# A change to a kernel

A Trainium2 kernel in raw Bass. Each change is traced through the code before it is run; then its result is given, and at the end why.

## The inputs

From the reference program:

~~~python
kernel_name = 'mk_hybrid_d1_jaxref_r8_883c7c'
~~~

The reference program's inputs, by name, type and shape:

~~~text
L0_attn_a_x: float32 [1, 2048, 128]
L0_attn_a_Wq: float32 [128, 128]
L0_attn_a_Wk: float32 [128, 128]
L0_attn_a_Wv: float32 [128, 128]
L0_attn_a_Wo: float32 [128, 128]
L0_attn_a_delta: float32 [128]
L0_attn_a_G1: float32 [128, 64]
L0_attn_a_G2: float32 [64, 128]
L0_attn_a_norm_w: float32 [128]
L0_attn_b_W_q: float32 [128, 128]
L0_attn_b_W_k: float32 [128, 128]
L0_attn_b_W_v: float32 [128, 128]
L0_attn_b_W_b: float32 [128, 4]
L0_attn_b_conv_w_q: float32 [128, 4]
L0_attn_b_conv_w_k: float32 [128, 4]
L0_attn_b_conv_w_v: float32 [128, 4]
L0_attn_b_fir_short_w: float32 [4, 32, 3]
L0_attn_b_fir_long_w: float32 [4, 32, 31]
L0_attn_b_W_fuse1: float32 [512, 256]
L0_attn_b_b_fuse1: float32 [256]
L0_attn_b_W_fuse2: float32 [256, 16]
L0_attn_b_b_fuse2: float32 [16]
L0_attn_b_others_log_tau: float32 [4]
L0_attn_b_norm_w: float32 [32]
L0_attn_b_W_o: float32 [128, 128]
L0_ffn_Wr: float32 [128, 16]
L0_ffn_br: float32 [16]
L0_ffn_W1: float32 [16, 128, 256]
L0_ffn_b1: float32 [16, 256]
L0_ffn_W2: float32 [16, 256, 128]
L0_ffn_b2: float32 [16, 128]
~~~

## The kernel

This version passes the check below. Parts that the changes do not touch are left out, as marked.

~~~python
from contextlib import ExitStack
import concourse.bass as bass
from concourse import mybir
ALU = mybir.AluOpType
ACT = mybir.ActivationFunctionType
AX = mybir.AxisListType.X
F32 = mybir.dt.float32
BF16 = mybir.dt.bfloat16
I32 = mybir.dt.int32
U32 = mybir.dt.uint32
P = 128
NT = 4
N = NT * P
CH = 32
NC = N // CH
LN_EPS = 1e-5
MAX_DECAY = 20.0
Z_MIN = -40.0
EXP_MIN = -80.0
def hybrid_kernel(nc, x, wq, wk, wv, wo, delta, g1, g2, norm_w, bwq, bwk, bwv, bwb, cwq, cwk, cwv, fir_s, fir_l,
                  wf1, bf1, wf2, bf2, log_tau, bnorm_w, bwo, wr, br, w1, b1, w2, b2, out):
    T = x.shape[1]
    NB = T // N
    E, _, HID = w1.shape
    HH = HID // P
    AH, AD = 2, 64
    BH, BD = 4, 32
    CAT = 3 * P
    TAPS = cwq.shape[1]
    HALO = TAPS - 1
    FS, FL = fir_s.shape[2], fir_l.shape[2]
    VHALO = FL - 1
    ctx = ExitStack()
    with ctx:
        def sb(name, shape, dt=F32):
            return ctx.enter_context(nc.sbuf_tensor(name, shape, dt))
        def sem(name):
            return ctx.enter_context(nc.semaphore(name))
        turn_sems = []
        def tsem(*names):
            made = [sem(n) for n in names]
            turn_sems.extend(made)
            return made
        bank = [ctx.enter_context(nc.psum_tensor(f"bank{i}", [P, 512], F32)) for i in range(8)]
        FH, FY = bank[0:2], bank[2]
        M0, M1, M2, M3 = M = bank[3:7]
        STATE = bank[7]
        X = sb("X", [P, T // P, P])
# ... lines 49 to 55 left out
        WC = sb("WC", [P, TAPS, CAT])
# ... lines 57 to 61 left out
        W1h, W1l = sb("W1h", [P, E, HID], BF16), sb("W1l", [P, E, HID], BF16)
# ... lines 63 to 71 left out
        ones = sb("ones", [1, P])
# ... lines 73 to 78 left out
        upneg, upinc = sb("upneg", [P, NT, P]), sb("upinc", [P, NT, P])
        same = sb("same", [P, P])
        lev = sb("lev", [P, 4, P])
        lev0 = sb("lev0", [P, P])
        zeros = sb("zeros", [P, P])
        class Norm:
            def __init__(self, s):
                self.st, self.mv = sb(f"st_{s}", [P, NT, 6]), sb(f"mv_{s}", [P, NT, 2])
                self.var, self.rstd = sb(f"var_{s}", [P, NT]), sb(f"rstd_{s}", [P, NT])
                self.xn = sb(f"xn_{s}", [P, NT, P])
                self.var_ready, self.rstd_ready, self.xn_ready = tsem(f"{s}_var", f"{s}_rstd", f"{s}_xn")
        fn, mn = Norm("moe"), Norm("mixer")
        xTf = sb("xTf", [P, N])
        xT = sb("xT", [P, HALO + N])
        scratch = sb("scratch", [P, 19 * 1024])
        used = [0]
        def cut(shape):
            n = 1
            for d in shape[1:]:
                n *= d
            v = scratch[:, used[0]:used[0] + n]
            used[0] += n
            names = "abc"[:len(shape) - 1]
            if len(names) > 1:
                v = v.rearrange(f"p ({' '.join(names)}) -> p {' '.join(names)}",
                                **{k: d for k, d in zip(names[1:], shape[2:])})
            return v
# ... lines 106 to 115 left out
        KV = cut([P, 4, NT, AD])
        AT = sb("AT", [P, AH, NT, P])
        SA = sb("SA", [P, NC + 1, AD])
# ... lines 119 to 128 left out
        comb, comb2 = sb("comb", [P, NT, E]), sb("comb2", [P, NT, E])
        cT = sb("cT", [E, N])
        h = sb("h", [P, 2, HH, N])
        W1f = h[:, :, :, :].rearrange("p a m n -> p (a m n)").rearrange("p (e n) -> p e n", n=HID)
        EH = E // 2
        used[0] = 0
        QB = CAT + BH
        thB = cut([P, NT, QB])
# ... lines 137 to 140 left out
        VK = cut([P, NT, BH, 2 * BD])
# ... lines 142 to 144 left out
        BA = cut([P, BH, NT, P])
        LT = cut([P, BH, NT, P])
# ... lines 147 to 150 left out
        used[0] = mark
        fsT, flT = cut([P, NT, P]), cut([P, NT, P])
        TT = sb("TT", [P, BH, NT, P])
        U, Wt = cut([P, NT, P]), cut([P, NT, P])
        wT = cut([P, N])
        ua = cut([P, NT, P])
        Sbd = sb("Sbd", [P, P])
# ... lines 158 to 165 left out
        m1_, m2_, m3_, m4_ = (BA[:, i, :, :] for i in range(4))
        assert used[0] <= scratch.shape[1]
        l_x, l_a, l_b, l_small, l_w1, l_w2 = (sem(n) for n in ("l_x", "l_a", "l_b", "l_small", "l_w1", "l_w2"))
        const_steps, consts, w1_split = sem("const_steps"), sem("consts"), sem("w1_split")
        s_rawT, s_rawTs, s_tap, s_tapT, s_tapS, s_b1T, s_itau = (
            sem(n) for n in ("s_rawT", "s_rawTs", "s_tap", "s_tapT", "s_tapS", "s_b1T", "s_itau"))
        zeroed, s_state0 = sem("zeroed"), sem("s_state0")
        stored, arrive, go = sem("stored"), sem("arrive"), (sem("go_even"), sem("go_odd"))
        vstep, mixer_done, moe_done, rms_var, rms_r = tsem("vector_steps", "mixer_done", "moe_done", "rms_var", "rms_r")
        f_xT, f_xTs, f_xl, f_lg, f_gap, f_th, f_comb, f_cT, f_cTs, f_b2, f_b2s, f_up, f_h, f_dn, f_acc = tsem(
            "f_xT", "f_xTs", "f_xl", "f_lg", "f_gap", "f_th", "f_comb", "f_cT", "f_cTs", "f_b2", "f_b2s", "f_up", "f_h",
            "f_dn", "f_acc")
        m_xT, m_xTs = tsem("m_xT", "m_xTs")
        a_proj, a_gate, a_g1s, a_vs, a_z, a_th, a_e, a_lnf, a_zl, a_k, a_q = tsem(
            "a_proj", "a_gate", "a_g1s", "a_vs", "a_z", "a_th", "a_e", "a_lnf", "a_zl", "a_k", "a_q")
        a_H, a_DT, a_D8, a_D16, a_D32, a_exps, a_q8, a_qk, a_ki = tsem(
# ... lines 182 to 201 left out
        def flat(t):
            return t[:, :, :].rearrange("p t d -> p (t d)")
        def tile(t, i):
            return t[:, i * P:(i + 1) * P]
        def heads(t):
            return t[:, :, :].rearrange("p t (h d) -> p (t h) d", d=BD)
        def spread(ap, n):
            return ap.unsqueeze(2).broadcast_to([P, ap.shape[1], n])
        x_dram = x[0].rearrange("(t p) d -> p t d", p=P)
        out_dram = out[0].rearrange("(t p) d -> p t d", p=P)
        MOE_STEPS = 5 + 4 * E + 2
        INV = 4 * BH + 2
        FIR_AT = 6
        GLA_PACE = [1, 1, 2, 4, 4, 6, 4, 4, 4, 4, 5, 5, 5, 4, 4, 4]
        DELTA_PACE = [1, 1, 2, 2, 2, 2, 3] + [1] * 4 + [1] * INV + [1, 1] + [1, 0] * NC + [1, 1, 1, 1, 1, 1, 1, 1, 1, 1]
        for pace in (GLA_PACE, DELTA_PACE):
            over = sum(pace) - (MOE_STEPS - 1)
            while over > 0:
                k = max(j for j in range(len(pace)) if pace[j])
                pace[k] -= 1
                over -= 1
        def turn(moe, gla, delta):
            mixer, pace = (gla, GLA_PACE) if gla else (delta, DELTA_PACE if delta else [])
            if moe:
                next(moe)
            for count in pace:
                next(mixer)
                for _ in range(count if moe else 0):
                    next(moe)
            for _ in range(MOE_STEPS - 1 - sum(pace) if moe else 0):
                next(moe)
            for rest in (moe, mixer):
                assert rest is None or next(rest, True), "steps left over"
        def turn_over(eng, parity):
            eng.drain().then_inc(arrive, 1)
            eng.wait_ge(go[parity], 1)
            eng.drain()
        def all_turns(eng, moe, gla, delta):
            turn(None, gla(0), None)
            turn_over(eng, 0)
            turn(moe(0), gla(1), None)
            turn_over(eng, 1)
            with eng.Fori(0, NB - 2) as i:
                turn(moe(i + 1), None, delta(i))
                turn_over(eng, 0)
                turn(moe(i), gla(i + 2), None)
                turn_over(eng, 1)
            turn(moe(NB - 1), None, delta(NB - 2))
            turn_over(eng, 0)
            turn(moe(NB - 2), None, delta(NB - 1))
            turn_over(eng, 1)
            turn(moe(NB - 1), None, None)
            eng.drain().then_inc(arrive, 1)
        block = ctx.enter_context(nc.Block())
        @block.sync
        def _(sp):
            sp.dma_start(X[:, :, :], x_dram).then_inc(l_x, 16)
            for t, src in ((Wq, wq), (Wk, wk), (Wv, wv), (Wo, wo), (G1, g1), (G2, g2)):
                sp.dma_start(t[:, :], src).then_inc(l_a, 16)
            col = "(p a) -> p a"
            sp.dma_start(deltac[:, :], delta.rearrange(col, a=1)).then_inc(l_a, 16)
            sp.dma_start(normc[:, :], norm_w.rearrange(col, a=1)).then_inc(l_a, 16)
            for i, (w, c) in enumerate(((bwq, cwq), (bwk, cwk), (bwv, cwv))):
                sp.dma_start(Wraw[:, i, :], w).then_inc(l_b, 16)
                sp.dma_start(cw[:, i, :], c).then_inc(l_b, 16)
            sp.dma_start(Wr[:, :], wr).then_inc(l_small, 16)
            sp.dma_start(brow[:, :], br.rearrange("(a n) -> a n", a=1)).then_inc(l_small, 16)
            sp.dma_start(b1rows[:, :], b1.rearrange("e (m h) -> (e m) h", h=P)).then_inc(l_small, 16)
            sp.dma_start(b2r[:, :], b2).then_inc(l_small, 16)
            sp.dma_start(bWb[:, :], bwb).then_inc(l_small, 16)
            sp.dma_start(bWo[:, :], bwo).then_inc(l_small, 16)
            sp.dma_start(firs[:, :], fir_s.rearrange("h d k -> (h d) k")).then_inc(l_small, 16)
            sp.dma_start(firl[:, :], fir_l.rearrange("h d k -> (h d) k")).then_inc(l_small, 16)
            sp.dma_start(Wf1[:, :, :], wf1.rearrange("(k p) n -> p k n", p=P)).then_inc(l_small, 16)
            sp.dma_start(Wf2[:, :, :], wf2.rearrange("(k p) n -> p k n", p=P)).then_inc(l_small, 16)
            for m in range(HH):
                sp.dma_start(bf1c[:, m:m + 1], bf1[m * P:(m + 1) * P].rearrange(col, a=1)).then_inc(l_small, 16)
            sp.dma_start(bf2row[:, :], bf2.rearrange("(a n) -> a n", a=1)).then_inc(l_small, 16)
            for i in range(BH):
                sp.dma_start(bnormc[i * BD:(i + 1) * BD, :], bnorm_w.rearrange(col, a=1)).then_inc(l_small, 16)
            sp.dma_start(itau[:, :], log_tau.rearrange("(a n) -> a n", a=1).broadcast_to([P, BH])).then_inc(l_small, 16)
            for i in range(2):
                if i:
                    sp.wait_ge(w1_split, i)
                sp.dma_start(W1f[:, :, :], w1[i * EH:(i + 1) * EH].rearrange("e d h -> d e h")).then_inc(l_w1, 16)
            def clear(parity):
                sp.wait_ge(arrive, 4)
                for first, count in turn_ranges:
                    sp.sem_clear(range(first, first + count))
                sp.sem_clear(arrive)
                sp.sem_clear(go[1 - parity])
                sp.sem_inc(go[parity], 1)
            def store(b):
                sp.wait_ge(moe_done, 1)
                sp.dma_start(out_dram[:, bass.ds(b * NT, NT), :], X[:, bass.ds(b * NT, NT), :]).then_inc(stored, 16)
            clear(0)
            clear(1)
            with sp.Fori(0, NB - 2) as i:
                clear(0)
                store(i)
                clear(1)
            clear(0)
            store(NB - 2)
            clear(1)
            store(NB - 1)
            sp.wait_ge(stored, 16 * NB)
        N_SMALL = 10 + HH + 1 + BH + 1
        @block.gpsimd
        def _(pool):
            steps = [0]
            def done(ins):
                steps[0] += 1
                ins.then_inc(const_steps, 1)
                pool.wait_ge(const_steps, steps[0])
            def keep(t, pattern, base, cm, fill=0.0, op=ALU.is_ge):
                done(pool.affine_select(out=t, in_=t, compare_op=op, fill=fill, base=base, pattern=pattern,
                                        channel_multiplier=cm))
            done(pool.memset(mhalf[:, :], -0.5))
            done(pool.memset(ones[:, :], 1.0))
            done(pool.memset(zeros[:, :], 0.0))
            done(pool.memset(ident[:, :], 0.0))
            keep(ident[:, :], [[-1, P]], 0, 1, 1.0, ALU.not_equal)
            done(pool.iota(iota_e[:, :].bitcast(I32), pattern=[[1, E]], base=0, channel_multiplier=0))
            done(pool.tensor_copy(iota_e[:, :], iota_e[:, :].bitcast(I32)))
            done(pool.memset(scan_on[:, :], 1.0))
            done(pool.memset(scan_on[:, :].rearrange("p (c i) -> p c i", i=CH)[:, :, 0:1], 0.0))
# ... lines 328 to 332 left out
                k = P // w
                keep(m[:, :, :], [[0, NT], [-w, k], [0, w // 2]], 0, 1)
                keep(m[:, :, :], [[0, NT], [w, k], [0, w // 2]], w // 2 - 1, -1)
            for m, v, s in ((upneg, -1.0, -1), (upinc, 1.0, 0)):
                done(pool.memset(m[:, :, :], v))
                keep(m[:, :, :], [[0, NT], [1, P]], s, -1)
                keep(m[:, :, :], [[0, NT], [-CH, P // CH], [0, CH]], 0, 1)
            done(pool.memset(same[:, :], 1.0))
            keep(same[:, :], [[-CH, P // CH], [0, CH]], 0, 1)
            keep(same[:, :], [[CH, P // CH], [0, CH]], CH - 1, -1)
            done(pool.memset(lev[:, :, :], 0.0))
            done(pool.memset(lev0[:, :], 0.0))
            for l in range(4):
                w = 4 << l
                left = lev[:, l, :].rearrange("p (k i) -> p k i", i=w)[:, :, 0:w // 2]
                done(pool.memset(left, 1.0))
                keep(left, [[-w, P // w], [0, w // 2]], -(w // 2), 1)
                keep(left, [[w, P // w], [0, w // 2]], w - 1, -1)
            right = lev0[:, :].rearrange("p (k i) -> p k i", i=2)[:, :, 1:2]
            done(pool.memset(right, 1.0))
            keep(right, [[-2, P // 2], [0, 1]], 0, 1)
            keep(right, [[2, P // 2], [0, 1]], 0, -1)
            pool.nop().then_inc(consts, 1)
            for i in range(2):
                half = slice(i * EH, (i + 1) * EH)
                pool.wait_ge(l_w1, 16 * (i + 1))
                done(pool.tensor_copy(W1h[:, half, :], W1f[:, :, :]))
                pool.tensor_tensor(W1l[:, half, :], W1f[:, :, :], W1h[:, half, :], ALU.subtract).then_inc(w1_split, 1)
            def power(out_, in_, n, waits, done_sem, value=1):
                pool.wait_ge(waits, value)
                pool.tensor_tensor(out_, in_, mhalf[:, 0:n], ALU.pow).then_inc(done_sem, 1)
            def norm(m):
                power(m.rstd[:, :], m.var[:, :], NT, m.var_ready, m.rstd_ready)
            def moe(b):
                norm(fn)
                for _ in range(MOE_STEPS):
                    yield
            def gla(b):
                norm(mn)
                for _ in range(len(GLA_PACE) - 1):
                    yield
                pool.wait_ge(a_k, 1)
                pool.wait_ge(a_q, 1)
                pool.wait_ge(a_exps, 2)
                pool.tensor_tensor(ki[:, :], ks[:, :], Et[:, :], ALU.mult).then_inc(a_ki, 1)
                pool.tensor_tensor(qi[:, :], qs[:, :], Ei[:, :], ALU.mult).then_inc(a_ki, 1)
                power(ssr[:, 0:8], ss[:, 0:8], 8, rms_var, rms_r)
                yield
            def delta(b):
                norm(mn)
                for _ in range(len(DELTA_PACE) - 1):
                    yield
                pool.tensor_copy(TT[:, :, :, :].rearrange("p h t i -> p (h t) i"),
                                 ident[:, :].unsqueeze(1).broadcast_to([P, BH * NT, P])).then_inc(b_ident, 1)
                power(ssr[:, 0:32], ss[:, 0:32], 32, b_ss, b_rn)
                pool.wait_ge(b_trs, 1)
                taps = [("odd", flB, firl, FL, i) for i in range(1, FL, 2)]
                for i in range(FS):
                    taps.insert(2 * i, ("short", fs, firs, FS, i))
                begun = []
                for k, (name, dst, w, n, i) in enumerate(taps):
                    src = vT[:, VHALO - (n - 1) + i:VHALO - (n - 1) + i + N]
                    if k > 1:
                        pool.wait_ge(pstep, 2 * k - 2)
                    if name in begun:
                        pool.tensor_scalar(tap[:, k % 2, :], src, w[:, i:i + 1], None, ALU.mult).then_inc(pstep, 1)
                        pool.wait_ge(pstep, 2 * k + 1)
                        pool.tensor_tensor(dst, dst, tap[:, k % 2, :], ALU.add).then_inc(pstep, 1)
                    else:
                        pool.tensor_scalar(dst, src, w[:, i:i + 1], None, ALU.mult).then_inc(pstep, 2)
                        begun.append(name)
                pool.wait_ge(pstep, 2 * len(taps))
                pool.drain().then_inc(b_fs, 1)
                power(ssr[:, 0:16], ss[:, 0:16], 16, rms_var, rms_r)
                yield
            all_turns(pool, moe, gla, delta)
        @block.scalar
        def _(act):
            for e0 in range(0, E, 4):
                act.dma_start(W2[:, e0:e0 + 4, :, :].rearrange("p e m n -> p (e m) n"),
                              w2[e0:e0 + 4].rearrange("e (m p) n -> p (e m) n", p=P)).then_inc(l_w2, 16)
            act.wait_ge(l_small, 16 * N_SMALL)
            act.activation(itau[:, :], itau[:, :], ACT.Exp, scale=-1.0).then_inc(s_itau, 1)
            act.wait_ge(s_rawT, 1)
            act.copy(WrawT[:, :, :].rearrange("p i d -> p (i d)"), M1[:, 0:3 * P]).then_inc(s_rawTs, 1)
            act.wait_ge(s_b1T, 1)
            act.copy(b1c[:, :], M3[:, 0:E * HH]).then_inc(s_rawTs, 1)
            for i in range(TAPS):
                act.wait_ge(s_tapT, i + 1)
                act.copy(WC[:, i, :], M2[:, 0:CAT]).then_inc(s_tapS, 1)
            def moe(b):
                yield
                act.wait_ge(f_xT, 1)
                act.copy(xTf[:, :], FH[0][:, :]).then_inc(f_xTs, 1)
                act.copy(xh[:, :], FH[0][:, :]).then_inc(f_xTs, 1)
                yield
                yield
                yield
                act.wait_ge(f_gap, 1)
                act.activation(th[:, :], gap[:, :], ACT.Tanh, scale=0.5).then_inc(f_th, 1)
                yield
                for e in range(E + 1):
                    if e < E:
                        for m in range(HH):
                            act.wait_ge(f_up, HH * e + m + 1)
                            if e >= 2 and m == 0:
                                act.wait_ge(f_dn, e - 1)
                            act.activation(h[:, e % 2, m, :], FH[m][:, :], ACT.Gelu,
                                           bias=b1c[:, e * HH + m:e * HH + m + 1]).then_inc(f_h, 1)
                            yield
                    if e == 1:
                        act.wait_ge(f_cT, 1)
                        act.copy(cT[:, :], FY[0:E, :]).then_inc(f_cTs, 1)
                        yield
                    if e:
                        yield
                        yield
                yield
            def norm_T():
                yield
                act.wait_ge(m_xT, 1)
                act.copy(xT[:, HALO:HALO + N], M0[:, :]).then_inc(m_xTs, 1)
            def gla(b):
                yield from norm_T()
                yield
                act.wait_ge(a_proj, 1)
                act.activation(thq[:, :], M1[:, :], ACT.Tanh, scale=0.5).then_inc(a_th, 1)
                act.wait_ge(a_proj, 3)
                act.copy(flat(va), M3[:, :]).then_inc(a_vs, 1)
                act.wait_ge(a_proj, 4)
                act.copy(g1T[:, :], M0[0:AD, :]).then_inc(a_g1s, 1)
                yield
                act.wait_ge(a_gate, 1)
                act.activation(flat(sg), M3[:, :], ACT.Tanh, scale=0.5).then_inc(a_th, 1)
                yield
                act.preload_act_table_set("natural_log_exp_and_others")
                act.wait_ge(a_z, 1)
                act.activation(ez[:, :], z[:, :], ACT.Exp, scale=-1.0).then_inc(a_e, 1)
                act.wait_ge(a_e, 1)
                act.activation(lnf[:, :], ez[:, :], ACT.Ln, bias=1.0).then_inc(a_lnf, 1)
                act.wait_ge(a_zl, 1)
                act.activation(ks[:, :], zl[:, :], ACT.Exp, scale=-1.0).then_inc(a_k, 1)
                act.wait_ge(a_H, 1)
                act.activation(Ei[:, :], H[:, :], ACT.Exp, scale=-1.0).then_inc(a_exps, 1)
                act.wait_ge(a_DT, 1)
                act.activation(Et[:, :], DT[:, :], ACT.Exp, scale=-1.0).then_inc(a_exps, 1)
                act.activation(Fd[:, :], H[:, CH - 1:N:CH], ACT.Exp, scale=-1.0).then_inc(a_exps, 1)
                act.wait_ge(a_D8, 1)
                act.activation(E8q[:, :], D8[:, :], ACT.Exp, scale=-1.0).then_inc(a_exps, 1)
                act.activation(E8k[:, :], D8[:, :], ACT.Exp).then_inc(a_exps, 1)
                act.wait_ge(a_D16, 2)
                act.activation(E16[:, :], D16[:, :], ACT.Exp, scale=-1.0).then_inc(a_exps, 1)
                act.wait_ge(a_D32, 2)
                act.activation(E32[:, :], D32[:, :], ACT.Exp, scale=-1.0).then_inc(a_exps, 1)
                yield
                yield
                yield
                yield
                act.wait_ge(a_kiT, 1)
                act.copy(flat(kt), M1[:, :]).then_inc(a_kts, 1)
                yield
                for c, bk in enumerate((M0, M2, M3, M1)):
                    act.wait_ge(a_KV, c + 1)
                    act.copy(KV[:, c, :, :].rearrange("p t d -> p (t d)"), bk[:, 0:NT * AD]).then_inc(a_KVs, 1)
                yield
                yield
                yield
                yield
                act.wait_ge(a_og, 1)
                act.activation(flat(osq), flat(og), ACT.Square).then_inc(a_osq, 1)
                yield
                act.wait_ge(a_oT, 1)
                act.activation(oT[:, :], M1[:, :], ACT.Copy, scale=normc[:, :]).then_inc(a_oTs, 1)
                yield
                yield
            def delta(b):
                yield from norm_T()
                yield
                for t in range(NT):
                    act.wait_ge(b_conv, t + 1)
                    act.activation(thB[:, t, :], M[(t + 1) % 4][:, 0:QB], ACT.Tanh, scale=0.5).then_inc(b_th, 1)
                    if t % 2:
                        yield
                act.copy(xT[:, 0:HALO], xT[:, N:N + HALO]).then_inc(b_halo, 1)
                act.wait_ge(b_s2, NT)
                act.activation(s2q[:, :, :], s2[:, :, 0:2 * P], ACT.Square).then_inc(b_sq, 1)
# ... lines 519 to 576 left out
                act.activation(oT[:, :], M1[:, :], ACT.Copy, scale=bnormc[:, :]).then_inc(b_oTs, 1)
                yield
                yield
            all_turns(act, moe, gla, delta)
        @block.tensor
        def _(pe):
            pe.wait_ge(consts, 1)
            pe.wait_ge(l_b, 16 * 6)
            for i in range(3):
# ... lines 586 to 602 left out
            def turn_tiles(dst, src, sig):
                for t in range(NT):
                    mm = pe.transpose(tile(dst, t), src[:, t, :], ident[:, :])
                mm.then_inc(sig, 1)
            xTn = xT[:, HALO:HALO + N]
            def moe(b):
                yield
                pe.wait_ge(fn.xn_ready, 1)
                turn_tiles(FH[0], fn.xn, f_xT)
                yield
                pe.wait_ge(f_xTs, 1)
                for t in range(NT):
                    o = FY[:, t * E:(t + 1) * E]
                    pe.matmul(o, tile(xTf, t), Wr[:, :], start=True, stop=False)
                    mm = pe.matmul(o, ones[:, :], brow[:, :], start=False, stop=True)
                mm.then_inc(f_lg, 1)
                yield
                yield
                yield
                pe.wait_ge(f_xTs, 2)
                pe.wait_ge(f_xl, 1)
                pe.wait_ge(w1_split, 2)
                pe.wait_ge(l_w2, 64)
                for e in range(E + 1):
                    if e < E:
                        for m in range(HH):
                            if e:
                                pe.wait_ge(f_h, HH * (e - 1) + m + 1)
                            o, c = FH[m][:, :], slice(m * P, (m + 1) * P)
                            pe.matmul(o, W1h[:, e, c], xh[:, :], start=True, stop=False)
                            pe.matmul(o, W1h[:, e, c], xl[:, :], start=False, stop=False)
                            pe.matmul(o, W1l[:, e, c], xh[:, :], start=False, stop=True).then_inc(f_up, 1)
                            yield
                    if e == 1:
                        pe.wait_ge(f_comb, 1)
                        for t in range(NT):
                            mm = pe.transpose(FY[0:E, t * P:(t + 1) * P], comb[:, t, :], ident[:, :])
                        mm.then_inc(f_cT, 1)
                        pe.wait_ge(f_cTs, 1)
                        for t in range(NT):
                            mm = pe.matmul(tile(FY, t), tile(cT, t), b2r[:, :], start=True, stop=True)
                        mm.then_inc(f_b2, 1)
                        yield
                    if e:
                        d = e - 1
                        pe.wait_ge(f_h, HH * e)
                        if d:
                            pe.wait_ge(f_acc, d)
                        else:
                            pe.wait_ge(f_b2s, 1)
                        for t in range(NT):
                            for m in range(HH):
                                mm = pe.matmul(tile(FY, t), tile(h[:, d % 2, m, :], t), W2[:, d, m, :],
                                               start=m == 0, stop=m == HH - 1)
                            if t == NT - 1:
                                mm.then_inc(f_dn, 1)
                            if t % 2:
                                yield
                yield
            def norm_T():
                yield
                pe.wait_ge(mn.xn_ready, 1)
                turn_tiles(M0, mn.xn, m_xT)
            def gla(b):
                yield from norm_T()
                yield
                pe.wait_ge(m_xTs, 1)
                pe.matmul(M1[:, :], Wq[:, :], xTn, start=True, stop=True).then_inc(a_proj, 1)
                pe.matmul(M2[:, :], Wk[:, :], xTn, start=True, stop=True).then_inc(a_proj, 1)
                for t in range(NT):
# ... lines 673 to 742 left out
                mm.then_inc(a_out, 1)
                yield
            def delta(b):
                yield from norm_T()
                yield
                pe.wait_ge(m_xTs, 1)
                for t in range(NT):
                    o = M[(t + 1) % 4]
                    for i in range(TAPS):
# ... lines 752 to 819 left out
                def hidden(k, m, src):
                    return pe.matmul((M3, M0)[m][:, :], Wf1[:, k, m * P:(m + 1) * P], src, start=k == 0, stop=k == 3)
# ... lines 822 to 877 left out
                    mm = pe.matmul(tile(M2, t), tile(oT, t), bWo[:, :], start=True, stop=True)
                mm.then_inc(b_out, 1)
                yield
            all_turns(pe, moe, gla, delta)
        @block.vector
        def _(dve):
            dve.memset(AT[:, :, :, :], 0.0)
# ... lines 885 to 895 left out
                ins.then_inc(s_tap, 1)
            dve.wait_ge(l_x, 16)
            dve.wait_ge(l_a, 16 * 8)
            dve.wait_ge(consts, 1)
            dve.wait_ge(l_small, 16 * N_SMALL)
            dve.wait_ge(s_itau, 1)
            dve.wait_ge(s_state0, 1)
            steps = [0]
            def step(ins):
                steps[0] += 1
                ins.then_inc(vstep, 1)
                return steps[0]
            def settle(k=None):
                dve.wait_ge(vstep, steps[0] if k is None else k)
            def xt(b, t):
                return X[:, bass.ds(b * NT + t, 1), :].rearrange("p a d -> p (a d)")
            def xblock(b):
                return X[:, bass.ds(b * NT, NT), :].rearrange("p t d -> p (t d)")
            def layer_norm(m, b):
                for t in range(NT):
                    step(dve.bn_stats(m.st[:, t, :], xt(b, t)))
                settle()
                for t in range(NT):
                    step(dve.bn_aggr(m.mv[:, t, :], m.st[:, t, :]))
                settle()
                dve.tensor_scalar(m.var[:, :], m.mv[:, :, 1], LN_EPS, None, ALU.add).then_inc(m.var_ready, 1)
                yield
                dve.wait_ge(m.rstd_ready, 1)
                for t in range(NT):
                    ins = dve.tensor_scalar(m.xn[:, t, :], xt(b, t), m.mv[:, t, 0:1], m.rstd[:, t:t + 1], ALU.subtract,
                                            ALU.mult)
                ins.then_inc(m.xn_ready, 1)
            def residual(sig, bk, b):
                dve.wait_ge(sig, 1)
                dve.tensor_tensor(xblock(b), xblock(b), bk[:, :], ALU.add).then_inc(mixer_done, 1)
            def rms_stats(width, sq):
# ... lines 932 to 941 left out
            def moe(b):
                steps[0] = 0
                yield from layer_norm(fn, b)
                yield
                dve.wait_ge(f_xTs, 2)
                dve.tensor_tensor(xl[:, :], FH[0][:, :], xh[:, :], ALU.subtract).then_inc(f_xl, 1)
                dve.wait_ge(fn.xn_ready, 1)
                step(dve.tensor_tensor(flat(acc), xblock(b), flat(fn.xn), ALU.add))
                yield
                dve.wait_ge(f_lg, 1)
                step(dve.tensor_copy(lg[:, :, :].rearrange("p t e -> p (t e)"), FY[:, 0:NT * E]))
                settle()
                for t in range(NT):
                    step(dve.max(top[:, t, :], lg[:, t, :]))
                settle()
                for t in range(NT):
                    step(dve.max_index(topi[:, t, :], top[:, t, :], lg[:, t, :]))
                dve.tensor_tensor(gap[:, :], top[:, :, 0], top[:, :, 1], ALU.subtract).then_inc(f_gap, 1)
                settle()
                step(dve.tensor_copy(topf[:, :, :], topi[:, :, :]))
                yield
                dve.wait_ge(f_th, 1)
                step(dve.tensor_scalar(wa[:, :], th[:, :], 0.5, 0.5, ALU.mult, ALU.add))
                step(dve.tensor_scalar(wb[:, :], th[:, :], -0.5, 0.5, ALU.mult, ALU.add))
                settle()
                for t in range(NT):
                    step(dve.tensor_scalar(comb[:, t, :], iota_e[:, :], topf[:, t, 0:1], wa[:, t:t + 1],
                                           ALU.is_equal, ALU.mult))
                    step(dve.tensor_scalar(comb2[:, t, :], iota_e[:, :], topf[:, t, 1:2], wb[:, t:t + 1],
                                           ALU.is_equal, ALU.mult))
                settle()
                dve.tensor_tensor(comb[:, :, :], comb[:, :, :], comb2[:, :, :], ALU.add).then_inc(f_comb, 1)
                dve.wait_ge(f_comb, 1)
                yield
                for e in range(E + 1):
                    if e > 1:
                        expert(b, e - 2)
                    if e < E:
                        yield
                        yield
                    if e == 1:
                        dve.wait_ge(f_b2, 1)
                        dve.tensor_tensor(flat(acc), flat(acc), FY[:, :], ALU.add).then_inc(f_b2s, 1)
                        yield
                    if e:
                        yield
                        yield
                expert(b, E - 1)
                yield
            def expert(b, d):
# ... lines 992 to 996 left out
                for t in range(NT):
                    ins = dve.scalar_tensor_tensor(acc[:, t, :] if d < E - 1 else xt(b, t), tile(FY, t),
                                                   comb[:, t, d:d + 1], acc[:, t, :], ALU.mult, ALU.add)
                ins.then_inc(f_acc if d < E - 1 else moe_done, 1)
            def gla(b):
                yield from layer_norm(mn, b)
                yield
                dve.wait_ge(a_proj, 2)
                dve.tensor_scalar(z[:, :], M2[:, :], deltac[:, :], Z_MIN, ALU.add, ALU.max).then_inc(a_z, 1)
                dve.wait_ge(a_th, 1)
                step(dve.tensor_scalar(thq[:, :], thq[:, :], 0.5, 0.5, ALU.mult, ALU.add))
# ... lines 1008 to 1024 left out
                HC = H[:, :].rearrange("p (k i) -> p k i", i=CH)
# ... lines 1026 to 1090 left out
                residual(a_out, M3, b)
                yield
            def delta(b):
                yield from layer_norm(mn, b)
                yield
                for t in range(NT):
                    dve.wait_ge(b_th, t + 1)
                    dve.scalar_tensor_tensor(s2[:, t, :], thB[:, t, 0:CAT], 1.0, M[(t + 1) % 4][:, 0:CAT], ALU.add,
# ... lines 1099 to 1236 left out
                yield
                residual(b_out, M2, b)
                yield
            all_turns(dve, moe, gla, delta)
_INS = ['L0_attn_a_x', 'L0_attn_a_Wq', 'L0_attn_a_Wk', 'L0_attn_a_Wv', 'L0_attn_a_Wo', 'L0_attn_a_delta', 'L0_attn_a_G1',
        'L0_attn_a_G2', 'L0_attn_a_norm_w', 'L0_attn_b_W_q', 'L0_attn_b_W_k', 'L0_attn_b_W_v', 'L0_attn_b_W_b',
        'L0_attn_b_conv_w_q', 'L0_attn_b_conv_w_k', 'L0_attn_b_conv_w_v', 'L0_attn_b_fir_short_w', 'L0_attn_b_fir_long_w',
        'L0_attn_b_W_fuse1', 'L0_attn_b_b_fuse1', 'L0_attn_b_W_fuse2', 'L0_attn_b_b_fuse2', 'L0_attn_b_others_log_tau',
        'L0_attn_b_norm_w', 'L0_attn_b_W_o', 'L0_ffn_Wr', 'L0_ffn_br', 'L0_ffn_W1', 'L0_ffn_b1', 'L0_ffn_W2', 'L0_ffn_b2']
def kernel(**inputs):
# ... lines 1247 to 1252 left out
    for name in _INS:
        a = _np.ascontiguousarray(inputs[name])
        arrays[f"in_{name}"] = a
        args.append(nc.dram_tensor(f"in_{name}", a.shape, _mybir.dt.from_np(a.dtype), kind="ExternalInput").ap())
    shape = inputs['L0_attn_a_x'].shape
    args.append(nc.dram_tensor("out_0", shape, _mybir.dt.float32, kind="ExternalOutput").ap())
# ... lines 1259 to 1262 left out
~~~

## The check

Each version is built for the chip and then run in the instruction-level simulator with its race detector on. The run must end, and the outputs must be finite and agree with the reference within bounds. A version can fail by a data race, a semaphore race, a deadlock, NaN or inf, wrong values, a read of memory that it has not written, or a refusal by the build. The simulator fills memory that was never written with NaN and refuses most reads of bytes that still belong to an earlier tile. The race detector takes semaphore waits and drains, with what follows from them, as order. Queue order serves between TensorE's matmuls and transposes, except in the row-tile case below; on another engine it does not order a compute instruction's write after an earlier compute instruction's read, whatever the distance. It also counts as data races, when nothing orders them, two engines on one PSUM bank and 32-partition quadrant, reads included; two matmuls from different row tiles of one tiling mode into one bank and quadrant; and two Pool instructions in which different Q7 cores both read or both write the same 16 partitions, the cores being counted from each operand's start partition. A wait on an engine's compute instruction covers its earlier compute instructions. Most reads of SBUF or PSUM bytes last written under another tensor's name are refused, padding included.

## Change 1, to the kernel above

~~~diff
--- before.py
+++ after.py
@@ -129,8 +129,6 @@
         comb, comb2 = sb("comb", [P, NT, E]), sb("comb2", [P, NT, E])
         cT = sb("cT", [E, N])
         h = sb("h", [P, 2, HH, N])
-        W1f = h[:, :, :, :].rearrange("p a m n -> p (a m n)").rearrange("p (e n) -> p e n", n=HID)
-        EH = E // 2
         used[0] = 0
         QB = CAT + BH
         thB = cut([P, NT, QB])
@@ -151,6 +149,9 @@
         used[0] = mark
         fsT, flT = cut([P, NT, P]), cut([P, NT, P])
         TT = sb("TT", [P, BH, NT, P])
+        EH = E // 2
+        W1f = [h[:, :, :, :].rearrange("p a m n -> p (a m n)").rearrange("p (e n) -> p e n", n=HID),
+               TT[:, :, :, :].rearrange("p a m n -> p (a m n)").rearrange("p (e n) -> p e n", n=HID)]
         U, Wt = cut([P, NT, P]), cut([P, NT, P])
         wT = cut([P, N])
         ua = cut([P, NT, P])
@@ -166,7 +167,7 @@
         m1_, m2_, m3_, m4_ = (BA[:, i, :, :] for i in range(4))
         assert used[0] <= scratch.shape[1]
         l_x, l_a, l_b, l_small, l_w1, l_w2 = (sem(n) for n in ("l_x", "l_a", "l_b", "l_small", "l_w1", "l_w2"))
-        const_steps, consts, w1_split = sem("const_steps"), sem("consts"), sem("w1_split")
+        const_steps, consts, w1_high, w1_split = (sem(n) for n in ("const_steps", "consts", "w1_high", "w1_split"))
         s_rawT, s_rawTs, s_tap, s_tapT, s_tapS, s_b1T, s_itau = (
             sem(n) for n in ("s_rawT", "s_rawTs", "s_tap", "s_tapT", "s_tapS", "s_b1T", "s_itau"))
         zeroed, s_state0 = sem("zeroed"), sem("s_state0")
@@ -175,7 +176,7 @@
         f_xT, f_xTs, f_xl, f_lg, f_gap, f_th, f_comb, f_cT, f_cTs, f_b2, f_b2s, f_up, f_h, f_dn, f_acc = tsem(
             "f_xT", "f_xTs", "f_xl", "f_lg", "f_gap", "f_th", "f_comb", "f_cT", "f_cTs", "f_b2", "f_b2s", "f_up", "f_h",
             "f_dn", "f_acc")
-        m_xT, m_xTs = tsem("m_xT", "m_xTs")
+        m_xT, = tsem("m_xT")
         a_proj, a_gate, a_g1s, a_vs, a_z, a_th, a_e, a_lnf, a_zl, a_k, a_q = tsem(
             "a_proj", "a_gate", "a_g1s", "a_vs", "a_z", "a_th", "a_e", "a_lnf", "a_zl", "a_k", "a_q")
         a_H, a_DT, a_D8, a_D16, a_D32, a_exps, a_q8, a_qk, a_ki = tsem(
@@ -212,45 +213,48 @@
         MOE_STEPS = 5 + 4 * E + 2
         INV = 4 * BH + 2
         FIR_AT = 6
-        GLA_PACE = [1, 1, 2, 4, 4, 6, 4, 4, 4, 4, 5, 5, 5, 4, 4, 4]
-        DELTA_PACE = [1, 1, 2, 2, 2, 2, 3] + [1] * 4 + [1] * INV + [1, 1] + [1, 0] * NC + [1, 1, 1, 1, 1, 1, 1, 1, 1, 1]
-        for pace in (GLA_PACE, DELTA_PACE):
-            over = sum(pace) - (MOE_STEPS - 1)
-            while over > 0:
-                k = max(j for j in range(len(pace)) if pace[j])
-                pace[k] -= 1
-                over -= 1
-        def turn(moe, gla, delta):
-            mixer, pace = (gla, GLA_PACE) if gla else (delta, DELTA_PACE if delta else [])
-            if moe:
-                next(moe)
+        GLA_PACE = [1, 1, 6, 5, 5, 5, 5, 5, 5, 4, 5, 4, 5, 4]
+        DELTA_PACE = [2, 2, 3, 2, 3] + [1] * 4 + [1] * INV + [1, 1] + [1, 0] * NC + [2, 2, 2, 2, 2, 1, 1, 1, 1, 1]
+        def turn(moe, mixer, pace, norm, late=False):
+            left = MOE_STEPS if moe else 0
+            def moe_steps(count):
+                nonlocal left
+                for _ in range(min(count, left)):
+                    next(moe)
+                    left -= 1
+            moe_steps(1)
             for count in pace:
                 next(mixer)
-                for _ in range(count if moe else 0):
-                    next(moe)
-            for _ in range(MOE_STEPS - 1 - sum(pace) if moe else 0):
-                next(moe)
-            for rest in (moe, mixer):
+                moe_steps(count)
+            if late:
+                moe_steps(left)
+            for _ in range(2 if norm else 0):
+                next(norm)
+                moe_steps(1)
+            moe_steps(left)
+            for rest in (moe, mixer, norm):
                 assert rest is None or next(rest, True), "steps left over"
         def turn_over(eng, parity):
             eng.drain().then_inc(arrive, 1)
             eng.wait_ge(go[parity], 1)
             eng.drain()
-        def all_turns(eng, moe, gla, delta):
-            turn(None, gla(0), None)
+        def all_turns(eng, moe, gla, delta, norm):
+            turn(None, None, [], norm(0))
             turn_over(eng, 0)
-            turn(moe(0), gla(1), None)
+            turn(None, gla(0, True), GLA_PACE, norm(1))
             turn_over(eng, 1)
+            turn(moe(0), gla(1), GLA_PACE, norm(0, True), late=True)
+            turn_over(eng, 0)
             with eng.Fori(0, NB - 2) as i:
-                turn(moe(i + 1), None, delta(i))
+                turn(moe(i + 1), delta(i), DELTA_PACE, norm(i + 2))
+                turn_over(eng, 1)
+                turn(moe(i), gla(i + 2), GLA_PACE, norm(i + 1))
                 turn_over(eng, 0)
-                turn(moe(i), gla(i + 2), None)
-                turn_over(eng, 1)
-            turn(moe(NB - 1), None, delta(NB - 2))
+            turn(moe(NB - 1), delta(NB - 2), DELTA_PACE, norm(NB - 1, True), late=True)
+            turn_over(eng, 1)
+            turn(moe(NB - 2), delta(NB - 1), DELTA_PACE, None)
             turn_over(eng, 0)
-            turn(moe(NB - 2), None, delta(NB - 1))
-            turn_over(eng, 1)
-            turn(moe(NB - 1), None, None)
+            turn(moe(NB - 1), None, [], None)
             eng.drain().then_inc(arrive, 1)
         block = ctx.enter_context(nc.Block())
         @block.sync
@@ -281,9 +285,7 @@
                 sp.dma_start(bnormc[i * BD:(i + 1) * BD, :], bnorm_w.rearrange(col, a=1)).then_inc(l_small, 16)
             sp.dma_start(itau[:, :], log_tau.rearrange("(a n) -> a n", a=1).broadcast_to([P, BH])).then_inc(l_small, 16)
             for i in range(2):
-                if i:
-                    sp.wait_ge(w1_split, i)
-                sp.dma_start(W1f[:, :, :], w1[i * EH:(i + 1) * EH].rearrange("e d h -> d e h")).then_inc(l_w1, 16)
+                sp.dma_start(W1f[i], w1[i * EH:(i + 1) * EH].rearrange("e d h -> d e h")).then_inc(l_w1, 16)
             def clear(parity):
                 sp.wait_ge(arrive, 4)
                 for first, count in turn_ranges:
@@ -294,15 +296,15 @@
             def store(b):
                 sp.wait_ge(moe_done, 1)
                 sp.dma_start(out_dram[:, bass.ds(b * NT, NT), :], X[:, bass.ds(b * NT, NT), :]).then_inc(stored, 16)
+            for parity in (0, 1, 0):
+                clear(parity)
+            with sp.Fori(0, NB - 2) as i:
+                clear(1)
+                store(i)
+                clear(0)
+            clear(1)
+            store(NB - 2)
             clear(0)
-            clear(1)
-            with sp.Fori(0, NB - 2) as i:
-                clear(0)
-                store(i)
-                clear(1)
-            clear(0)
-            store(NB - 2)
-            clear(1)
             store(NB - 1)
             sp.wait_ge(stored, 16 * NB)
         N_SMALL = 10 + HH + 1 + BH + 1
@@ -317,10 +319,11 @@
                 done(pool.affine_select(out=t, in_=t, compare_op=op, fill=fill, base=base, pattern=pattern,
                                         channel_multiplier=cm))
             done(pool.memset(mhalf[:, :], -0.5))
-            done(pool.memset(ones[:, :], 1.0))
-            done(pool.memset(zeros[:, :], 0.0))
             done(pool.memset(ident[:, :], 0.0))
             keep(ident[:, :], [[-1, P]], 0, 1, 1.0, ALU.not_equal)
+            done(pool.memset(zeros[:, :], 0.0))
+            done(pool.memset(ones[:, :], 1.0))
+            pool.nop().then_inc(consts, 1)
             done(pool.iota(iota_e[:, :].bitcast(I32), pattern=[[1, E]], base=0, channel_multiplier=0))
             done(pool.tensor_copy(iota_e[:, :], iota_e[:, :].bitcast(I32)))
             done(pool.memset(scan_on[:, :], 1.0))
@@ -333,42 +336,49 @@
                 k = P // w
                 keep(m[:, :, :], [[0, NT], [-w, k], [0, w // 2]], 0, 1)
                 keep(m[:, :, :], [[0, NT], [w, k], [0, w // 2]], w // 2 - 1, -1)
-            for m, v, s in ((upneg, -1.0, -1), (upinc, 1.0, 0)):
-                done(pool.memset(m[:, :, :], v))
-                keep(m[:, :, :], [[0, NT], [1, P]], s, -1)
-                keep(m[:, :, :], [[0, NT], [-CH, P // CH], [0, CH]], 0, 1)
-            done(pool.memset(same[:, :], 1.0))
-            keep(same[:, :], [[-CH, P // CH], [0, CH]], 0, 1)
-            keep(same[:, :], [[CH, P // CH], [0, CH]], CH - 1, -1)
-            done(pool.memset(lev[:, :, :], 0.0))
-            done(pool.memset(lev0[:, :], 0.0))
-            for l in range(4):
-                w = 4 << l
-                left = lev[:, l, :].rearrange("p (k i) -> p k i", i=w)[:, :, 0:w // 2]
-                done(pool.memset(left, 1.0))
-                keep(left, [[-w, P // w], [0, w // 2]], -(w // 2), 1)
-                keep(left, [[w, P // w], [0, w // 2]], w - 1, -1)
-            right = lev0[:, :].rearrange("p (k i) -> p k i", i=2)[:, :, 1:2]
-            done(pool.memset(right, 1.0))
-            keep(right, [[-2, P // 2], [0, 1]], 0, 1)
-            keep(right, [[2, P // 2], [0, 1]], 0, -1)
             pool.nop().then_inc(consts, 1)
-            for i in range(2):
-                half = slice(i * EH, (i + 1) * EH)
-                pool.wait_ge(l_w1, 16 * (i + 1))
-                done(pool.tensor_copy(W1h[:, half, :], W1f[:, :, :]))
-                pool.tensor_tensor(W1l[:, half, :], W1f[:, :, :], W1h[:, half, :], ALU.subtract).then_inc(w1_split, 1)
+            def delta_constants():
+                for m, v, s in ((upneg, -1.0, -1), (upinc, 1.0, 0)):
+                    done(pool.memset(m[:, :, :], v))
+                    keep(m[:, :, :], [[0, NT], [1, P]], s, -1)
+                    keep(m[:, :, :], [[0, NT], [-CH, P // CH], [0, CH]], 0, 1)
+                done(pool.memset(same[:, :], 1.0))
+                keep(same[:, :], [[-CH, P // CH], [0, CH]], 0, 1)
+                keep(same[:, :], [[CH, P // CH], [0, CH]], CH - 1, -1)
+                done(pool.memset(lev[:, :, :], 0.0))
+                done(pool.memset(lev0[:, :], 0.0))
+                for l in range(4):
+                    w = 4 << l
+                    left = lev[:, l, :].rearrange("p (k i) -> p k i", i=w)[:, :, 0:w // 2]
+                    done(pool.memset(left, 1.0))
+                    keep(left, [[-w, P // w], [0, w // 2]], -(w // 2), 1)
+                    keep(left, [[w, P // w], [0, w // 2]], w - 1, -1)
+                right = lev0[:, :].rearrange("p (k i) -> p k i", i=2)[:, :, 1:2]
+                done(pool.memset(right, 1.0))
+                keep(right, [[-2, P // 2], [0, 1]], 0, 1)
+                keep(right, [[2, P // 2], [0, 1]], 0, -1)
+                pool.nop().then_inc(consts, 1)
+            def w1_small():
+                for i in range(2):
+                    pool.wait_ge(w1_high, i + 1)
+                    pool.tensor_tensor(W1l[:, i * EH:(i + 1) * EH, :], W1f[i], W1h[:, i * EH:(i + 1) * EH, :],
+                                       ALU.subtract).then_inc(w1_split, 1)
             def power(out_, in_, n, waits, done_sem, value=1):
                 pool.wait_ge(waits, value)
                 pool.tensor_tensor(out_, in_, mhalf[:, 0:n], ALU.pow).then_inc(done_sem, 1)
-            def norm(m):
+            def rstd(m):
                 power(m.rstd[:, :], m.var[:, :], NT, m.var_ready, m.rstd_ready)
+            def norm(b, late=False):
+                rstd(mn)
+                yield
+                yield
             def moe(b):
-                norm(fn)
+                rstd(fn)
                 for _ in range(MOE_STEPS):
                     yield
-            def gla(b):
-                norm(mn)
+            def gla(b, first=False):
+                if first:
+                    delta_constants()
                 for _ in range(len(GLA_PACE) - 1):
                     yield
                 pool.wait_ge(a_k, 1)
@@ -376,10 +386,11 @@
                 pool.wait_ge(a_exps, 2)
                 pool.tensor_tensor(ki[:, :], ks[:, :], Et[:, :], ALU.mult).then_inc(a_ki, 1)
                 pool.tensor_tensor(qi[:, :], qs[:, :], Ei[:, :], ALU.mult).then_inc(a_ki, 1)
+                if first:
+                    w1_small()
                 power(ssr[:, 0:8], ss[:, 0:8], 8, rms_var, rms_r)
                 yield
             def delta(b):
-                norm(mn)
                 for _ in range(len(DELTA_PACE) - 1):
                     yield
                 pool.tensor_copy(TT[:, :, :, :].rearrange("p h t i -> p (h t) i"),
@@ -405,7 +416,7 @@
                 pool.drain().then_inc(b_fs, 1)
                 power(ssr[:, 0:16], ss[:, 0:16], 16, rms_var, rms_r)
                 yield
-            all_turns(pool, moe, gla, delta)
+            all_turns(pool, moe, gla, delta, norm)
         @block.scalar
         def _(act):
             for e0 in range(0, E, 4):
@@ -420,6 +431,10 @@
             for i in range(TAPS):
                 act.wait_ge(s_tapT, i + 1)
                 act.copy(WC[:, i, :], M2[:, 0:CAT]).then_inc(s_tapS, 1)
+            def w1_large():
+                act.wait_ge(l_w1, 32)
+                for i in range(2):
+                    act.copy(W1h[:, i * EH:(i + 1) * EH, :], W1f[i]).then_inc(w1_high, 1)
             def moe(b):
                 yield
                 act.wait_ge(f_xT, 1)
@@ -448,13 +463,12 @@
                         yield
                         yield
                 yield
-            def norm_T():
+            def norm(b, late=False):
                 yield
                 act.wait_ge(m_xT, 1)
-                act.copy(xT[:, HALO:HALO + N], M0[:, :]).then_inc(m_xTs, 1)
-            def gla(b):
-                yield from norm_T()
-                yield
+                act.copy(xT[:, HALO:HALO + N], M0[:, :])
+                yield
+            def gla(b, first=False):
                 act.wait_ge(a_proj, 1)
                 act.activation(thq[:, :], M1[:, :], ACT.Tanh, scale=0.5).then_inc(a_th, 1)
                 act.wait_ge(a_proj, 3)
@@ -484,6 +498,8 @@
                 act.activation(E16[:, :], D16[:, :], ACT.Exp, scale=-1.0).then_inc(a_exps, 1)
                 act.wait_ge(a_D32, 2)
                 act.activation(E32[:, :], D32[:, :], ACT.Exp, scale=-1.0).then_inc(a_exps, 1)
+                if first:
+                    w1_large()
                 yield
                 yield
                 yield
@@ -506,8 +522,6 @@
                 yield
                 yield
             def delta(b):
-                yield from norm_T()
-                yield
                 for t in range(NT):
                     act.wait_ge(b_conv, t + 1)
                     act.activation(thB[:, t, :], M[(t + 1) % 4][:, 0:QB], ACT.Tanh, scale=0.5).then_inc(b_th, 1)
@@ -577,7 +591,7 @@
                 act.activation(oT[:, :], M1[:, :], ACT.Copy, scale=bnormc[:, :]).then_inc(b_oTs, 1)
                 yield
                 yield
-            all_turns(act, moe, gla, delta)
+            all_turns(act, moe, gla, delta, norm)
         @block.tensor
         def _(pe):
             pe.wait_ge(consts, 1)
@@ -659,14 +673,12 @@
                             if t % 2:
                                 yield
                 yield
-            def norm_T():
+            def norm(b, late=False):
                 yield
                 pe.wait_ge(mn.xn_ready, 1)
                 turn_tiles(M0, mn.xn, m_xT)
-            def gla(b):
-                yield from norm_T()
-                yield
-                pe.wait_ge(m_xTs, 1)
+                yield
+            def gla(b, first=False):
                 pe.matmul(M1[:, :], Wq[:, :], xTn, start=True, stop=True).then_inc(a_proj, 1)
                 pe.matmul(M2[:, :], Wk[:, :], xTn, start=True, stop=True).then_inc(a_proj, 1)
                 for t in range(NT):
@@ -743,9 +755,6 @@
                 mm.then_inc(a_out, 1)
                 yield
             def delta(b):
-                yield from norm_T()
-                yield
-                pe.wait_ge(m_xTs, 1)
                 for t in range(NT):
                     o = M[(t + 1) % 4]
                     for i in range(TAPS):
@@ -878,7 +887,7 @@
                     mm = pe.matmul(tile(M2, t), tile(oT, t), bWo[:, :], start=True, stop=True)
                 mm.then_inc(b_out, 1)
                 yield
-            all_turns(pe, moe, gla, delta)
+            all_turns(pe, moe, gla, delta, norm)
         @block.vector
         def _(dve):
             dve.memset(AT[:, :, :, :], 0.0)
@@ -896,10 +905,7 @@
                 ins.then_inc(s_tap, 1)
             dve.wait_ge(l_x, 16)
             dve.wait_ge(l_a, 16 * 8)
-            dve.wait_ge(consts, 1)
-            dve.wait_ge(l_small, 16 * N_SMALL)
-            dve.wait_ge(s_itau, 1)
-            dve.wait_ge(s_state0, 1)
+            dve.wait_ge(consts, 2)
             steps = [0]
             def step(ins):
                 steps[0] += 1
@@ -925,6 +931,11 @@
                     ins = dve.tensor_scalar(m.xn[:, t, :], xt(b, t), m.mv[:, t, 0:1], m.rstd[:, t:t + 1], ALU.subtract,
                                             ALU.mult)
                 ins.then_inc(m.xn_ready, 1)
+            def norm(b, late=False):
+                if late:
+                    dve.wait_ge(moe_done, 1)
+                yield from layer_norm(mn, b)
+                yield
             def residual(sig, bk, b):
                 dve.wait_ge(sig, 1)
                 dve.tensor_tensor(xblock(b), xblock(b), bk[:, :], ALU.add).then_inc(mixer_done, 1)
@@ -998,9 +1009,9 @@
                     ins = dve.scalar_tensor_tensor(acc[:, t, :] if d < E - 1 else xt(b, t), tile(FY, t),
                                                    comb[:, t, d:d + 1], acc[:, t, :], ALU.mult, ALU.add)
                 ins.then_inc(f_acc if d < E - 1 else moe_done, 1)
-            def gla(b):
-                yield from layer_norm(mn, b)
-                yield
+            def gla(b, first=False):
+                if first:
+                    steps[0] = 0
                 dve.wait_ge(a_proj, 2)
                 dve.tensor_scalar(z[:, :], M2[:, :], deltac[:, :], Z_MIN, ALU.add, ALU.max).then_inc(a_z, 1)
                 dve.wait_ge(a_th, 1)
@@ -1091,8 +1102,6 @@
                 residual(a_out, M3, b)
                 yield
             def delta(b):
-                yield from layer_norm(mn, b)
-                yield
                 for t in range(NT):
                     dve.wait_ge(b_th, t + 1)
                     dve.scalar_tensor_tensor(s2[:, t, :], thB[:, t, 0:CAT], 1.0, M[(t + 1) % 4][:, 0:CAT], ALU.add,
@@ -1237,7 +1246,7 @@
                 yield
                 residual(b_out, M2, b)
                 yield
-            all_turns(dve, moe, gla, delta)
+            all_turns(dve, moe, gla, delta, norm)
 _INS = ['L0_attn_a_x', 'L0_attn_a_Wq', 'L0_attn_a_Wk', 'L0_attn_a_Wv', 'L0_attn_a_Wo', 'L0_attn_a_delta', 'L0_attn_a_G1',
         'L0_attn_a_G2', 'L0_attn_a_norm_w', 'L0_attn_b_W_q', 'L0_attn_b_W_k', 'L0_attn_b_W_v', 'L0_attn_b_W_b',
         'L0_attn_b_conv_w_q', 'L0_attn_b_conv_w_k', 'L0_attn_b_conv_w_v', 'L0_attn_b_fir_short_w', 'L0_attn_b_fir_long_w',
~~~

### Trace

1. The diff, hunk by hunk.
   - `W1f` becomes a pair of views, one on `h` and one on `TT`.
   - `w1_high` is added and `m_xTs` removed.
   - The paces lose their two norm slots. `turn` takes a separate `norm` generator and `late`. `all_turns` gains a prologue turn and its parities shift.
   - SP issues both w1 loads at once, and its `clear`/`store` order shifts.
   - Pool reorders mhalf, ident, zeros and ones, and posts `consts` three times. `delta_constants` and `w1_small` move into `gla(0, True)`.
   - ACT gains `w1_large`. Its norm copy into xT loses its increment.
   - PE moves its transposes into M0 to the norm and drops the `m_xTs` waits.
   - DVE waits for `consts` 2, drops the `l_small`, `s_itau` and `s_state0` waits, and gains `norm` and a step reset.

2. Shapes of the new views. Four W2 loads (`l_w2, 64`) give E=16, EH=8. The PE moe yields are 5 + 16·HH + 1 + 32 + 1, which must equal MOE_STEPS = 5+64+2 = 71, so HH=2 and HID=256. `h` holds 2·2·512 = 2048 fp32 per partition and `TT` holds 4·4·128 = 2048. A half of W1 is 8·256 = 2048. Both views fit exactly, and no space is added.

3. Do the w1 loads and the split have order? Both DMAs share `l_w1`, and the Trainium skill's DMA page warns that an intermediate value of a shared semaphore proves nothing. ACT waits for the full 32, so both have landed. The copies post `w1_high` 1 and 2; Pool waits `i + 1` before it reads `W1f[i]` and `W1h`. PE waits `w1_split` 2 in moe(0), in turn 3. `h` is first written by Gelu in turn 3 and `TT` by Pool in the first delta, both after a turn-over that drains Pool. Each view keeps its tensor's own name.

4. Can `w1_small` hang? Pool has already issued ki and qi when it waits for `w1_high`. ACT reaches `w1_large` after its `a_D32` activation. The printed ACT waits before that are on a_proj, a_gate, a_z, a_e, a_zl, a_H, a_DT, a_D8, a_D16 and a_D32; none needs Pool's later `power`. Closed, subject to the unseen DVE lines.

5. Constants. `consts` 1 follows ident, zeros and ones, each waited for by `done`. The Trainium skill's PSUM page says a nop's increment is no completion signal, but here every preceding instruction has been waited for through `const_steps`. Increments 1, 2 and 3 all come from Pool in order, so no wait is ambiguous. No printed line waits for 3. The delta constants are made in turn 2, and the first delta is turn 4; `eng.drain().then_inc(arrive, 1)` and `go` order them. Whether gla reads `upinc` or `same` is in left-out lines.

6. Removed DVE waits. Before its first turn-over, DVE now runs only `norm(0)`: it reads X, after `l_x`. ACT waits for `l_small` and issues the itau Exp before it arrives, so the turn-over passes both on. The producer of `s_state0` is left out; an engine's preamble work is drained before its `arrive` as well.

7. Generator counts. Each gla and delta lost two yields. GLA_PACE goes from 16 to 14 entries; the head of DELTA_PACE from 7 to 5, its tail stays at ten. Norm yields twice on each engine: DVE (layer_norm's one plus one), Pool two, ACT two, PE two. `next(rest, True)` then exhausts each. GLA counts sum to 60; 1+60+2 = 63, and 8 moe steps remain. DELTA is 12+4+18+2+16+15 = 67; 1+67+2 = 70, and one remains. `min(count, left)` guards the None case. All engines share the order.

8. Parities. Engines: 0, 1, 0, then (1, 0) per trip, then 1, 0. SP: `(0, 1, 0)`, loop 1 and 0, then 1 and 0. `store(i)` comes after `clear(1)`, during the turn of moe(i) with gla(i+2). `store(NB-2)` falls in the turn of moe(NB-2), `store(NB-1)` in the last one. Each waits for `moe_done` of that turn.

9. Data order of norms. Turn 1 norms block 0 for gla(0); turn 2 norms 1; turn 3 norms 0 for delta(0). This last needs moe(0): `late` runs every moe step first, and `dve.wait_ge(moe_done, 1)` covers the X writes.
   Trip i: norm(i+2) reads the input while delta(i) and moe(i+1) write other blocks. norm(i+1) follows moe(i+1) of the preceding half. On the last trip, i=NB-3, norm(NB-2) serves delta(NB-2). Then norm(NB-1, True) follows moe(NB-1). All blocks match.

10. Does the early norm overwrite xT or its halo? delta(i) makes its convolutions from xT and copies `xT[:, N:N + HALO]` to the front before the norm copy writes that range. That is a write after a read on ACT, and queue order does not serve. The chain is later ACT work → `b_oTs` → PE output matmul → `b_out` → DVE residual → `xn_ready` → PE → `m_xT` → ACT. PE's wait on `b_oTs` is in a left-out line, but its matmul reads oT. The same chain covers M0: ACT's readers of M0 precede oT, and DVE's precede `xn_ready`. PE's xT readers precede `m_xT` in PE order. The gla norm leaves columns 0:HALO alone, so the halo survives to the next delta.

11. Does removing `m_xTs` leave PE reading xT early? The ACT copy is issued before ACT's drain and arrival; PE's gla or delta begins after `go`. Closed.

12. Step counts. `steps[0]` is 0 for turn 1. Turn 2 has no moe, and `gla(0, True)` resets it before any step; turn 3 on, moe resets it first. `vstep` is cleared at each turn-over, so `settle` agrees. The mn semaphores rise once a turn, since mixers no longer norm. `moe_done` in late turns is cleared only after all four arrivals. Pool's `rstd(mn)` follows its mixer power, whose `rms_var` does not depend on the norm.

13. Weighing. No fault follows from the printed lines. The riskiest new access is the norm's copy into xT while the mixer's turn is still open, closed by `act.wait_ge(m_xT, 1)` with its chain; next is the late norm, closed by `dve.wait_ge(moe_done, 1)`. Remaining doubt lies in left-out gla reads of the deferred constants. The forecast is a pass.

Verdict before the run: it passes the check (chance of passing: 80 in 100).

### Result

The version passed the check.

## Why change 1 passed

A near version failed with a semaphore race:

~~~text
SemaphoreRace: Activation (I-603) waits for semaphore $110 l_w1 >= 16, which can be met by SP (I-85) (incremented it to 16) and also by SP (I-86) (incremented it to 32): on hardware the wait may pass after either.
~~~

From that version to this one:

~~~diff
--- before.py
+++ after.py
@@ -433,6 +433,6 @@
                 act.copy(WC[:, i, :], M2[:, 0:CAT]).then_inc(s_tapS, 1)
             def w1_large():
+                act.wait_ge(l_w1, 32)
                 for i in range(2):
-                    act.wait_ge(l_w1, 16 * (i + 1))
                     act.copy(W1h[:, i * EH:(i + 1) * EH, :], W1f[i]).then_inc(w1_high, 1)
             def moe(b):
~~~

The riskiest place is the start-up split of W1. Before the change, `if i: sp.wait_ge(w1_split, i)` kept SP from issuing the second load until Pool had passed `l_w1` 16 and read the first half. The change gives each half its own view, on `h` and on `TT`, and drops that wait, so both loads can be in flight on one semaphore.

`act.wait_ge(l_w1, 32)` keeps this right. 32 is the sum of both increments of 16, so it cannot be met while either load is unfinished. The copies that follow may read both views, and `w1_high` then releases Pool.

The near version had `act.wait_ge(l_w1, 16 * (i + 1))` in the loop. Its message names that wait at 16 and the two SP increments, I-85 to 16 and I-86 to 32: either could let it pass. The deciding rule stands in the message. The Trainium skill's page on DMA bandwidth and descriptors gives the ground: engines finish independently, and with two DMAs sharing a semaphore the later one's early completions can fill the count. On a chip the near version's first copy could therefore read W1 bytes that have not landed (not run).

The early norm is the other risk. `act.wait_ge(m_xT, 1)` and `dve.wait_ge(moe_done, 1)` guard it.

The trace in hindsight. The forecast was right. Step 3 decided it: it saw that both DMAs share `l_w1`, that an intermediate value proves nothing, and that the wait is for the full 32. The near run confirms exactly this.

Step 6 is too wide in "Before its first turn-over, DVE now runs only `norm(0)`": `dve.memset(AT[:, :, :, :], 0.0)` and the `s_tap` instructions also run before it. Step 1 lists mhalf among the reordered constants, but its memset stays first. Step 13 ranks the copy into xT and the late norm as the riskiest places and does not name the W1 split, where the near version failed.

The recounts hold: HH = 2, 2048 elements per view, 60 and 67 pace steps, 8 and 1 left over, and the parities.

Steps 4, 5, 6 and 10 rested partly on left-out lines: the DVE side of gla, the readers of the deferred constants, the source of `s_state0`, and PE's wait on `b_oTs`. The pass settles these for the check, not for the chip.

To carry over. When a change removes the only wait that kept two DMA loads on one semaphore apart, check that every consumer waits for the sum of both increments, itself or through an engine that has waited for it (as Pool does here through `w1_high`), or that each load has its own semaphore.
